# Shared `small` PSUM bank schedule moved by one step across the attention iteration, with the max and context turns reordered on TensorE, ScalarE and VectorE

A Trainium2 kernel in raw Bass, reviewed for correctness before it was run.

## The reference

~~~python
import numpy as np
import jax
import jax.numpy as jnp
def _softmax(x, axis=-1):
    return jax.nn.softmax(x, axis=axis)
def _gelu(x):
    return jax.nn.gelu(x, approximate=True)
def _silu(x):
    return jax.nn.silu(x)
def _sigmoid(x):
    return jax.nn.sigmoid(x)
def _layernorm(x, axis=-1, eps=1e-05):
    m = jnp.mean(x, axis=axis, keepdims=True)
    v = jnp.var(x, axis=axis, keepdims=True)
    return (x - m) / jnp.sqrt(v + eps)
def _scatter_add(tgt, idx, src, axis=0):
    return tgt.at[idx].add(src)
def _segment_sum(src, seg, n):
    return jax.ops.segment_sum(src, seg, n)
kernel_name = 'mk_seq_preln_d1_jaxref_r8_7bbbba'
def setup_inputs(seed: int=0):
    np.random.seed(seed)
    _w = jnp.asarray
    def _L0_attn_setup():
        import jax, jax.numpy as jnp
        import numpy as np
        EMBED_DIM = 128
        NUM_HEADS = 16
        HEAD_DIM = EMBED_DIM // NUM_HEADS
        LORA_R = 8
        ALPHA = 1.0
        B, S = (2, 256)
        def lora_linear(x, W, b, A, Bm):
            return x @ W.T + b + x @ A.T @ Bm.T * (ALPHA / LORA_R)
        key = jax.random.key(seed)
        ks = jax.random.split(key, 20)
        d = {'x': jax.random.normal(ks[0], (B, S, EMBED_DIM), dtype=jnp.float32)}
        names = ['q', 'k', 'v', 'o']
        i = 1
        for n in names:
            d['W' + n] = jax.random.normal(ks[i], (EMBED_DIM, EMBED_DIM), jnp.float32) * 0.02
            i += 1
            d['b' + n] = jnp.zeros((EMBED_DIM,), jnp.float32)
            d['A' + n] = jax.random.normal(ks[i], (LORA_R, EMBED_DIM), jnp.float32) * 0.02
            i += 1
            d['B' + n] = jax.random.normal(ks[i], (EMBED_DIM, LORA_R), jnp.float32) * 0.02
            i += 1
        d['rezero'] = jnp.zeros((1,), jnp.float32) + 0.1
        return d
    _L0_attn_in = _L0_attn_setup()
    def _L0_ffn_setup():
        import jax, jax.numpy as jnp
        import numpy as np
        B, T, C = (4, 256, 128)
        E, H, K = (8, 256, 2)
        key = jax.random.key(seed)
        ks = jax.random.split(key, 7)
        s_in = 1.0 / np.sqrt(C)
        s_hid = 1.0 / np.sqrt(H)
        return {'x': jax.random.normal(ks[0], (B, T, C), dtype=jnp.float32), 'gate_w': jax.random.uniform(ks[1], (C, E), jnp.float32, -s_in, s_in), 'gate_b': jnp.zeros((E,), jnp.float32), 'w1': jax.random.uniform(ks[2], (E, C, H), jnp.float32, -s_in, s_in), 'b1': jax.random.uniform(ks[3], (E, H), jnp.float32, -s_in, s_in), 'w2': jax.random.uniform(ks[4], (E, H, C), jnp.float32, -s_hid, s_hid), 'b2': jax.random.uniform(ks[5], (E, C), jnp.float32, -s_hid, s_hid)}
    _L0_ffn_in = _L0_ffn_setup()
    _d = {'L0_attn_x': _L0_attn_in['x'], 'L0_attn_Wq': _L0_attn_in['Wq'], 'L0_attn_bq': _L0_attn_in['bq'], 'L0_attn_Aq': _L0_attn_in['Aq'], 'L0_attn_Bq': _L0_attn_in['Bq'], 'L0_attn_Wk': _L0_attn_in['Wk'], 'L0_attn_bk': _L0_attn_in['bk'], 'L0_attn_Ak': _L0_attn_in['Ak'], 'L0_attn_Bk': _L0_attn_in['Bk'], 'L0_attn_Wv': _L0_attn_in['Wv'], 'L0_attn_bv': _L0_attn_in['bv'], 'L0_attn_Av': _L0_attn_in['Av'], 'L0_attn_Bv': _L0_attn_in['Bv'], 'L0_attn_Wo': _L0_attn_in['Wo'], 'L0_attn_bo': _L0_attn_in['bo'], 'L0_attn_Ao': _L0_attn_in['Ao'], 'L0_attn_Bo': _L0_attn_in['Bo'], 'L0_attn_rezero': _L0_attn_in['rezero'], 'L0_ffn_gate_w': _L0_ffn_in['gate_w'], 'L0_ffn_gate_b': _L0_ffn_in['gate_b'], 'L0_ffn_w1': _L0_ffn_in['w1'], 'L0_ffn_b1': _L0_ffn_in['b1'], 'L0_ffn_w2': _L0_ffn_in['w2'], 'L0_ffn_b2': _L0_ffn_in['b2']}
    _x0 = _d['L0_attn_x']
    _d['L0_attn_x'] = jax.random.normal(jax.random.fold_in(jax.random.key(seed), 1), (16, 512, 128), dtype=_x0.dtype)
    del _x0
    return _d
def reference(L0_attn_x, L0_attn_Wq, L0_attn_bq, L0_attn_Aq, L0_attn_Bq, L0_attn_Wk, L0_attn_bk, L0_attn_Ak, L0_attn_Bk, L0_attn_Wv, L0_attn_bv, L0_attn_Av, L0_attn_Bv, L0_attn_Wo, L0_attn_bo, L0_attn_Ao, L0_attn_Bo, L0_attn_rezero, L0_ffn_gate_w, L0_ffn_gate_b, L0_ffn_w1, L0_ffn_b1, L0_ffn_w2, L0_ffn_b2):
    def _L0_attn_ref(x, Wq, bq, Aq, Bq, Wk, bk, Ak, Bk, Wv, bv, Av, Bv, Wo, bo, Ao, Bo, rezero):
        import jax, jax.numpy as jnp
        import numpy as np
        EMBED_DIM = 128
        NUM_HEADS = 16
        HEAD_DIM = EMBED_DIM // NUM_HEADS
        LORA_R = 8
        ALPHA = 1.0
        B, S = (2, 256)
        def lora_linear(x, W, b, A, Bm):
            return x @ W.T + b + x @ A.T @ Bm.T * (ALPHA / LORA_R)
        bsz, seq_len, _ = x.shape
        Q = lora_linear(x, Wq, bq, Aq, Bq).reshape(bsz, seq_len, NUM_HEADS, HEAD_DIM)
        K = lora_linear(x, Wk, bk, Ak, Bk).reshape(bsz, seq_len, NUM_HEADS, HEAD_DIM)
        V = lora_linear(x, Wv, bv, Av, Bv).reshape(bsz, seq_len, NUM_HEADS, HEAD_DIM)
        scores = jnp.einsum('bqhd,bkhd->bhqk', Q, K) / np.sqrt(HEAD_DIM).astype(np.float32)
        slopes = 0.5 ** jnp.arange(NUM_HEADS, dtype=jnp.float32)
        pos = jnp.arange(seq_len, dtype=jnp.float32)
        rel = pos[None, :] - pos[:, None]
        scores = scores + slopes[None, :, None, None] * rel[None, None, :, :]
        attn = jax.nn.softmax(scores, axis=-1)
        out = jnp.einsum('bhqk,bkhd->bqhd', attn, V).reshape(bsz, seq_len, EMBED_DIM)
        out = lora_linear(out, Wo, bo, Ao, Bo)
        return x + rezero * out
    def _L0_ffn_ref(x, gate_w, gate_b, w1, b1, w2, b2):
        import jax, jax.numpy as jnp
        import numpy as np
        B, T, C = (4, 256, 128)
        E, H, K = (8, 256, 2)
        b, t, c = x.shape
        xf = x.reshape(b * t, c)
        logits = xf @ gate_w + gate_b
        probs = jax.nn.softmax(logits, axis=-1)
        gates, expert_idx = jax.lax.top_k(probs, K)
        h = jax.nn.relu(jnp.einsum('nc,ech->neh', xf, w1) + b1)
        expert_out = jnp.einsum('neh,ehc->nec', h, w2) + b2
        onehot = jax.nn.one_hot(expert_idx, E, dtype=xf.dtype)
        weights = jnp.einsum('nk,nke->ne', gates, onehot)
        out = jnp.einsum('ne,nec->nc', weights, expert_out)
        return out.reshape(b, t, c)
    x = L0_attn_x
    x = x + _L0_attn_ref(_layernorm(x, axis=-1), L0_attn_Wq, L0_attn_bq, L0_attn_Aq, L0_attn_Bq, L0_attn_Wk, L0_attn_bk, L0_attn_Ak, L0_attn_Bk, L0_attn_Wv, L0_attn_bv, L0_attn_Av, L0_attn_Bv, L0_attn_Wo, L0_attn_bo, L0_attn_Ao, L0_attn_Bo, L0_attn_rezero)
    x = x + _L0_ffn_ref(_layernorm(x, axis=-1), L0_ffn_gate_w, L0_ffn_gate_b, L0_ffn_w1, L0_ffn_b1, L0_ffn_w2, L0_ffn_b2)
    return x
_drawn_inputs = setup_inputs
def setup_inputs(seed=0):
    import zlib
    import numpy as np
    out = dict(_drawn_inputs(seed))
    spreads = {'L0_attn_bq': (0.0, 0.8),
     'L0_attn_bk': (0.0, 2.0),
     'L0_attn_bv': (0.0, 0.8),
     'L0_attn_bo': (0.0, 2.0),
     'L0_ffn_gate_b': (0.0, 0.562)}
    factors = {'L0_attn_Wq': 8.0,
     'L0_attn_Aq': 52.527,
     'L0_attn_Bq': 53.173,
     'L0_attn_Wk': 8.0,
     'L0_attn_Ak': 43.313,
     'L0_attn_Bk': 42.931,
     'L0_attn_Wv': 8.0,
     'L0_attn_Av': 64.0,
     'L0_attn_Bv': 64.0,
     'L0_attn_Wo': 8.0,
     'L0_attn_Ao': 64.0,
     'L0_attn_Bo': 64.0,
     'L0_ffn_b1': 31.439,
     'L0_ffn_b2': 8.0,
     'L0_ffn_w1': 3.036}
    for name, (base, spread) in spreads.items():
        noise = np.random.default_rng([zlib.crc32(name.encode()), seed]).standard_normal(out[name].shape)
        drawn = base * np.exp(spread * noise) if base else spread * noise
        out[name] = jnp.asarray(drawn.astype(out[name].dtype))
    for name, factor in factors.items():
        out[name] = (out[name] * factor).astype(out[name].dtype)
    return out
~~~

## The kernel before

This version passed the check below.

Parts that the change does not touch are left out, as marked.

~~~python
from contextlib import ExitStack
import concourse.bass as bass
from concourse import mybir
F32 = mybir.dt.float32
F32R = mybir.dt.float32r
I32 = mybir.dt.int32
ALU = mybir.AluOpType
ACT = mybir.ActivationFunctionType
AX_X = mybir.AxisListType.X
P = 128
B = 16
S = 512
C = 128
H = 16
D = C // H
R = 8
E = 8
F = 256
TOP = 2
QT = S // P
G = 4
J = H // G
STEPS = G * QT
TILES = STEPS * J
FC = F // P
EPS = 1e-5
LORA_SCALE = 1.0 / R
QK_SCALE = float(1.0 / (D ** 0.5))
RSQRT_SEED = float(0x5F3759DF)
TURN = 2
PRING = 2
SRING = 3
GH = G // 2
PART_ROWS = J * D
POS_ROW = 3 * PART_ROWS
MAX_ROW = POS_ROW + 2 * J
ALL_ROWS = MAX_ROW + 2 * J
STACK_DMAS = 3 + 3 * J
MAX_DMAS = 16 * 2
NEWTON = 3
CTX_STEPS = (6, 7, 8, 11)
def hold(eng, sem, value, held):
    need(eng, sem, value)
    eng.sem_inc(held, 1)
class Trip:
    def __init__(self, eng, reg):
        self.eng, self.reg, self.gained = eng, reg, {}
    def since(self, sem, per_trip):
        key = (sem.name, per_trip)
        if key not in self.gained:
            self.gained[key] = self.eng.snap(self.reg * per_trip)
        return self.gained[key]
def need(eng, sem, value):
    if isinstance(value, tuple):
        trip, per_trip, plus = value
        assert plus > 0
        with eng.register() as target:
            eng.reg_add(target, trip.since(sem, per_trip), plus)
            eng.wait_ge(sem, target)
    elif value > 0:
        eng.wait_ge(sem, value)
def count(it, per, plus, turn=TURN):
    trip, c = it
    return per * c + plus if trip is None else (trip, turn * per, per * c + plus)
def later(it, n):
    return (it[0], it[1] + n)
def small_uses(i):
    if i == -1:
        return ["xn0", "q0", "k0", "v0", "xn1", "q1", "k1", "maxA"]
    if i == B:
        return ["ctx0", "ctx1", "ctx2", "ctx3", "attn", "out"]
    names = ["maxB"]
    if i + 1 < B:
        names += ["v"]
    if i + 2 < B:
        names += ["xn", "q", "k"]
    if i >= 1:
        names += ["ctx0", "ctx1", "ctx2"]
    if i + 1 < B:
        names += ["maxA"]
    if i >= 1:
        names += ["ctx3", "attn", "out"]
    return names
def small_count(it, name):
    trip, c = it
    n = sum(len(small_uses(i)) for i in range(-1, c)) + small_uses(c).index(name)
    return n if trip is None else (trip, TURN * len(small_uses(TURN)), n)
def then(value, n):
    return value[:2] + (value[2] + n,) if isinstance(value, tuple) else value + n
def chain(eng, step):
    eng.sem_clear(step)
    n = [0]
    def link(ins):
        n[0] += 1
        ins.then_inc(step, 1)
        eng.wait_ge(step, n[0])
    return link
def attention(nc, ctx, d, X1, shared):
    def sb(name, shape, dt=F32):
        return ctx.enter_context(nc.sbuf_tensor(name, shape, dt))
    def sem(name):
        return ctx.enter_context(nc.semaphore(name))
    ident = shared["ident"]
    WT = sb("WT", [P, 4, C])
    LA = shared["LA"]
    LB = sb("LB", [R, 4, C])
    qk_bias = sb("qk_bias", [P, 2])
    bv_all = sb("bv_all", [P, C])
    bo_all = sb("bo_all", [P, C])
    rezero = sb("rezero", [P, 1])
    zeros = sb("zeros", [P, 1])
    x_in = shared["x_in"]
    stats = sb("stats", [P, QT, 6])
    mv = sb("mv", [P, QT, 2])
    nr = sb("nr", [P, 4, QT])
    xn = shared["xn"]
    xnT = shared["xnT"]
    qk_full = shared["qk_full"]
    qk_hi = shared["qk_hi"]
    qk_lo = shared["qk_lo"]
    Qst = [sb(f"Qst{m}", [P, G, S], F32R) for m in range(TURN)]
    Kst = [shared["room"], sb("Kst1", [P, J, G, S], F32R)]
    V32 = [sb(f"V32_{m}", [P, QT, H, 32]) for m in range(TURN)]
    w1 = V32[0][:, :, :, :].rearrange("p q h n -> p (q h n)").rearrange("p (e f) -> p e f", f=F)
    rowmax = sb("rowmax", [P, 2, 2 * J, QT])
    nm_hi = [sb(f"nm_hi{h}", [2 * J * QT, P], F32R) for h in range(2)]
    nm_lo = [sb(f"nm_lo{h}", [2 * J * QT, P], F32R) for h in range(2)]
    probs = shared["probs"]
    ctxT = [sb(f"ctxT{m}", [P, G, S]) for m in range(TURN)]
    inv = sb("inv", [P, QT, H])
    attn = sb("attn", [P, QT, C])
    attnT = sb("attnT", [P, S])
    k_aug = [probs[32 * h:32 * h + ALL_ROWS - POS_ROW, :, :, :] for h in range(2)]
    q_aug = probs[64:64 + MAX_ROW - POS_ROW, 0, :, :]
    PS = shared["PS"]
    def ring(b, k):
        return (TILES * (b[1] % TURN) + k) % SRING
    def freed(b, k):
        at = ring(b, k)
        if k >= SRING:
            return count(b, TILES, k - SRING + 1)
        before = (None, b[1] + 1)
        last = max(n for n in range(TILES) if ring(before, n) == at)
        return count(b, TILES, last + 1 - TILES)
    sc_bank = lambda b, k: PS[:, ring(b, k), :]
    LAST_BANKS = (0, 1, 3, 4, 5)
    def st_bank(b, k):
        if b == (None, B - 1):
            return PS[:, LAST_BANKS[k % len(LAST_BANKS)], :]
        return PS[:, SRING + ring(b, k), :]
    def st_freed(b, k):
        if b != (None, B - 1):
# ... lines 153 to 191 left out
    def xn_turned(it):
        trip, c = it
        if trip is None and c < 2:
            return then(small_count((None, -1), f"xn{c}"), 1)
        return then(small_count(later(it, -2), "xn"), 1)
    def projected(it, name):
        trip, c = it
        if trip is None and c < 2:
            return then(small_count((None, -1), f"{name}{c}"), 1)
        return then(small_count(later(it, -2), name), 1)
# ... lines 202 to 214 left out
    TRIPS = (B - 4) // TURN
    def head_of(k):
        return (k + 2) % J
    def attention_sync(sp):
# ... lines 219 to 245 left out
        def place_negmax(it, half):
            m = it[1] % TURN
            turned = (later(it, -1), "maxA") if half == 0 else (it, "maxB")
            need(sp, small_emptied, then(small_count(*turned), 1))
            for n, part in enumerate((nm_hi[half], nm_lo[half])):
# ... lines 251 to 292 left out
    def attention_gpsimd(pool):
        pool.memset(Kst[0][0:POS_ROW, :, :, :].bitcast(F32), 0.0).then_inc(k_clear[0], 1)
        def layer_norm(it):
# ... lines 296 to 311 left out
            need(pool, normalised, count(it, 1, 1))
            if it[0] is None and it[1] == 0:
                pool.wait_ge(bias_ready, 1)
            X = rows_of(it)
# ... lines 316 to 318 left out
        def split(it):
            m = it[1] % TURN
            for t in range(2):
                hold(pool, small_emptied, projected(it, "qk"[t]), pool_held)
                if t == 0 and it[1] >= 1:
                    for half in range(2):
                        hold(pool, stacked[half], count(it, 16 * STACK_DMAS, 0), pool_held)
# ... lines 326 to 353 left out
    def attention_tensor(pe, prepare):
# ... lines 355 to 367 left out
        def project_v(it, name):
# ... lines 369 to 372 left out
            filled(last)
        def turn_max(it, b, half, name):
            need(pe, max_taken, count(b, TILES, TILES // 2 * (half + 1)))
            fill(it, name)
            filled(pe.transpose(small[0:2 * J * QT, 0:P], rowmax[:, half, :, :].rearrange("p n q -> p (n q)"),
                                ident[:, :]))
        def turn_ctx(it, b, q, name):
            need(pe, ctx_copied, count(b, G, G))
            fill(it, name)
            m = b[1] % TURN
            for g in range(G):
                last = pe.transpose(small[:, g * P:(g + 1) * P], ctxT[m][:, g, q * P:(q + 1) * P], ident[:, :])
            filled(last)
        def turn_attn(it):
            fill(it, "attn")
            for q in range(QT):
                last = pe.transpose(small[:, q * P:(q + 1) * P], attn[:, q, :], ident[:, :])
            filled(last)
        def project_o(it):
            fill(it, "out")
            for q in range(QT):
                last = pe.matmul(small[:, q * P:(q + 1) * P], attnT[:, q * P:(q + 1) * P], WT[:, 3, :],
                                 start=True, stop=True)
            filled(last)
        def score(b, k):
            s, j = k // J, k % J
            g, q = s // QT, s % QT
            m = b[1] % TURN
            need(pe, max_taken, freed(b, k))
            pe.matmul(sc_bank(b, k), Qst[m][0:MAX_ROW, g, q * P:(q + 1) * P], Kst[m][0:MAX_ROW, j, g, :],
                      start=True, stop=True).then_inc(scores_ready, 1)
        def score_t(b, k):
            s, j = k // J, head_of(k)
            g, q = s // QT, s % QT
            m = b[1] % TURN
            need(pe, probs_ready, st_freed(b, k))
            pe.matmul(st_bank(b, k), Kst[m][0:ALL_ROWS, j, g, q * P:(q + 1) * P], Qst[m][0:ALL_ROWS, g, :],
                      start=True, stop=True).then_inc(st_ready, 1)
        def weigh(b, s):
            g, q = s // QT, s % QT
            m = b[1] % TURN
            need(pe, probs_ready, count(b, TILES, J * (s + 1)))
            if q == 0:
                need(pe, ctx_copied, count(b, G, g))
            for j in range(J):
                last = pe.matmul(ctx_bank[32 * j:32 * j + 32, :], V32[m][:, q, G * g + j, :],
                                 probs[:, s % PRING, j, :], start=(q == 0), stop=(q == QT - 1))
            last.then_inc(probs_used, 1)
        pe.wait_ge(weights_in, 16 * 7)
        for n in range(4):
            last = pe.matmul(small[:, n * C:(n + 1) * C], LA[:, n, :], LB[:, n, :], start=True, stop=True)
        last.then_inc(lora_done, 1)
        pe.wait_ge(consts_ready, 16)
        pe.wait_ge(weights_ready, 3)
        first = (None, -1)
        for b in range(2):
            turn_xn(first, (None, b), f"xn{b}")
            project_qk(first, f"q{b}", 0)
            project_qk(first, f"k{b}", 1)
            if b == 0:
                project_v(first, "v0")
        pe.wait_ge(aug_placed, 16 * 3 * TURN)
        b0 = (None, 0)
        for k in range(TILES):
            if k % (TILES // 2) == 0:
                pe.wait_ge(stacked[k // (TILES // 2)], 16 * STACK_DMAS)
            score(b0, k)
            if k == TILES // 2 + 4:
                turn_max(first, b0, 0, "maxA")
        def iteration(it, i):
            ahead = i + 1 < B
            b1, b2 = later(it, 1), later(it, 2)
            for s in range(STEPS):
                if ahead and s % (STEPS // 2) == 0:
                    need(pe, stacked[s // (STEPS // 2)], count(b1, 16 * STACK_DMAS, 16 * STACK_DMAS))
                if s == 0:
                    turn_max(it, it, 1, "maxB")
                    need(pe, negmax_placed[0], count(it, MAX_DMAS, MAX_DMAS))
                if s == 8:
                    need(pe, negmax_placed[1], count(it, MAX_DMAS, MAX_DMAS))
                if s == 2 and ahead:
                    project_v(it, "v")
                if i + 2 < B:
                    if s == 3:
                        turn_xn(it, b2, "xn")
                    if s == 4:
                        project_qk(it, "q", 0)
                    if s == 5:
                        project_qk(it, "k", 1)
                if i >= 1:
                    if s in CTX_STEPS:
                        q = CTX_STEPS.index(s)
                        turn_ctx(it, later(it, -1), q, f"ctx{q}")
                    if s == 12:
                        turn_attn(it)
                    if s == 13:
                        project_o(it)
                if s == 9 and ahead:
                    turn_max(it, b1, 0, "maxA")
                for j in range(J):
                    if ahead:
                        score(b1, J * s + j)
                    score_t(it, J * s + j)
                if s >= 1:
                    weigh(it, s - 1)
                elif i >= 1:
                    weigh(later(it, -1), STEPS - 1)
                if not ahead:
                    prepare(s)
        schedule(pe, iteration)
        last = (None, B - 1)
        weigh(last, STEPS - 1)
        end = (None, B)
        def tail(e):
            if e < QT:
                turn_ctx(end, last, e, f"ctx{e}")
            if e == QT:
                turn_attn(end)
            if e == QT + 1:
                project_o(end)
        return tail
    def attention_scalar(act, prepare):
        act.dma_start(ident[:, :], d["ident"]).then_inc(consts_ready, 16)
        def exp_tile(b, k):
            s, j = k // J, head_of(k)
            need(act, st_ready, count(b, TILES, k + 1))
            if k % J == 0:
                need(act, probs_used, count(b, STEPS, s - PRING + 1))
            act.activation(probs[:, s % PRING, j, :], st_bank(b, k), ACT.Exp).then_inc(probs_ready, 1)
        def copy_ctx(b, g):
            need(act, probs_used, count(b, STEPS, QT * (g + 1)))
            act.activation(ctxT[b[1] % TURN][:, g, :], ctx_bank, ACT.Copy).then_inc(ctx_copied, 1)
        def copy_small(it, name, out):
            need(act, small_filled, then(small_count(it, name), 1))
            act.activation(out, small, ACT.Copy).then_inc(small_emptied, 1)
        def copy_qk(it, b, name, t):
            need(act, small_filled, then(small_count(it, name), 1))
            need(act, qk_split, count(b, 2, t - 1))
            act.activation(qk_full[t][:, :], small, ACT.Identity, bias=qk_bias[:, t:t + 1],
                           scale=QK_SCALE if t == 0 else 1.0).then_inc(small_emptied, 1)
        def negate_max(it, b, half, name):
            need(act, small_filled, then(small_count(it, name), 1))
            need(act, negmax_placed[half], count(b, MAX_DMAS, 0))
            act.activation(nm_hi[half][:, :], small[0:2 * J * QT, 0:P], ACT.Copy, scale=-1.0).then_inc(negmax_hi, 1)
        act.wait_ge(consts_ready, 16)
        act.activation(zeros[:, :], ident[:, 0:1], ACT.Exp)
        act.wait_ge(weights_ready, 3)
        first = (None, -1)
        for b in range(2):
            copy_small(first, f"xn{b}", xnT[:, :])
            copy_qk(first, (None, b), f"q{b}", 0)
            copy_qk(first, (None, b), f"k{b}", 1)
        act.dma_start(shared["w2"][:, :, :, :], d["w2"].rearrange("e (k p) c -> p e k c", p=P)).then_inc(experts_in, 16)
        act.dma_start(shared["b1"][:, :], d["b1T"]).then_inc(experts_in, 16)
        negate_max(first, (None, 0), 0, "maxA")
        act.wait_ge(aug_placed, 16 * 3 * TURN)
        def iteration(it, i):
            b1, b2 = later(it, 1), later(it, 2)
            for s in range(STEPS):
                for j in range(J):
                    if j == 1:
                        if s >= 1 and s % QT == 1 and s > 1:
                            copy_ctx(it, s // QT - 1)
                        if s == 1 and i >= 1:
                            copy_ctx(later(it, -1), G - 1)
                    if j == 2:
                        if s == 0:
                            negate_max(it, it, 1, "maxB")
                        if i + 2 < B:
                            if s == 3:
                                copy_small(it, "xn", xnT[:, :])
                            if s == 4:
                                copy_qk(it, b2, "q", 0)
                            if s == 5:
                                copy_qk(it, b2, "k", 1)
                        if s == 9 and i + 1 < B:
                            negate_max(it, b1, 0, "maxA")
                        if s == 12 and i >= 1:
                            copy_small(it, "attn", attnT[:, :])
                    exp_tile(it, J * s + j)
                if i == B - 1:
                    prepare(s)
        schedule(act, iteration)
        copy_ctx((None, B - 1), G - 1)
        def tail(e):
            if e == QT:
                copy_small((None, B), "attn", attnT[:, :])
        return tail
    def attention_vector(dve, prepare):
        def statistics(it):
            dve.sem_clear(stats_step)
            need(dve, x_loaded, count(it, 16, 16))
            need(dve, xn_ready, count(it, 1, 0))
            for q in range(QT):
                last = dve.bn_stats(stats[:, q, :], x_in[:, q, :])
            last.then_inc(stats_step, 1)
            dve.wait_ge(stats_step, 1)
            for q in range(QT):
                last = dve.bn_aggr(mv[:, q, :], stats[:, q:q + 1, :])
            last.then_inc(stats_ready, 1)
        def take_max(b, k):
            s, j = k // J, k % J
            g, q = s // QT, s % QT
            need(dve, scores_ready, count(b, TILES, k + 1))
            col = 2 * j + g % 2
            dve.reduce_max(rowmax[:, g // 2, col, q:q + 1], sc_bank(b, k), AX_X).then_inc(max_taken, 1)
        def place_v(it, b, name):
            need(dve, small_filled, then(small_count(it, name), 1))
            m = b[1] % TURN
            need(dve, probs_used, count(b, STEPS, -STEPS))
            dve.tensor_tensor(V32[m][:, :, :, 0:D], small.rearrange("p (q h d) -> p q h d", q=QT, d=D),
                              bv_all[:, :].rearrange("p (h d) -> p h d", d=D).unsqueeze(1)
                              .to_broadcast([P, QT, H, D]), ALU.add).then_inc(small_emptied, 1)
        def negmax_rest(it, b, half, name):
            need(dve, negmax_hi, count(b, 2, half + 1))
            dve.scalar_tensor_tensor(out=nm_lo[half][:, :], in0=small[0:2 * J * QT, 0:P], scalar=-1.0,
                                     in1=nm_hi[half][:, :].bitcast(F32), op0=ALU.mult, op1=ALU.subtract)\
               .then_inc(small_emptied, 1)
        def scale_ctx(it, b, q, name):
            dve.sem_clear(inv_ready)
            need(dve, small_filled, then(small_count(it, name), 1))
            heads = small.rearrange("p (h r) -> p h r", r=32)
            dve.reciprocal(inv[:, q, :], heads[:, :, D]).then_inc(inv_ready, 1)
            dve.wait_ge(inv_ready, 1)
            dve.tensor_tensor(attn[:, q, :].rearrange("p (h d) -> p h d", d=D), heads[:, :, 0:D],
                              inv[:, q, :].unsqueeze(2).to_broadcast([P, H, D]), ALU.mult)\
               .then_inc(small_emptied, 1)
        def add_out(it, b):
            need(dve, small_filled, then(small_count(it, "out"), 1))
            X = rows_of(b)
            dve.tensor_tensor(X, small.rearrange("p (q c) -> p q c", q=QT), X, ALU.add).then_inc(small_emptied, 1)
        first = (None, -1)
        statistics((None, 0))
        dve.wait_ge(weights_in, 16 * 7)
        dve.wait_ge(lora_done, 1)
        dve.scalar_tensor_tensor(out=WT[:, :, :], in0=small.rearrange("p (n c) -> p n c", n=4), scalar=LORA_SCALE,
                                 in1=WT[:, :, :], op0=ALU.mult, op1=ALU.add).then_inc(weights_ready, 1)
        dve.tensor_scalar(bo_all[:, :], bo_all[:, :], rezero[:, 0:1], None, ALU.mult).then_inc(bias_ready, 1)
        dve.wait_ge(weights_ready, 1)
        dve.tensor_scalar(WT[:, 3, :], WT[:, 3, :], rezero[:, 0:1], None, ALU.mult).then_inc(weights_ready, 1)
        dve.tensor_scalar(qk_bias[:, 0:1], qk_bias[:, 0:1], QK_SCALE, None, ALU.mult).then_inc(weights_ready, 1)
        dve.memset(Kst[1][0:POS_ROW, :, :, :].bitcast(F32), 0.0).then_inc(k_clear[1], 1)
        for t in range(2):
            need(dve, small_emptied, then(small_count(first, f"{'qk'[t]}0"), 1))
            dve.tensor_copy(qk_hi[t][:, :], qk_full[t][:, :]).then_inc(first_hi, 1)
            dve.wait_ge(first_hi, t + 1)
            dve.tensor_tensor(qk_lo[t][:, :], qk_full[t][:, :], qk_hi[t][:, :].bitcast(F32), ALU.subtract)\
               .then_inc(qk_split, 1)
            if t == 0:
                statistics((None, 1))
        dve.wait_ge(v_clear, 2 * TURN)
        place_v(first, (None, 0), "v0")
        for k in range(TILES):
            if k == TILES // 4:
                statistics((None, 2))
            take_max((None, 0), k)
            if k == TILES // 2 + 6:
                negmax_rest(first, (None, 0), 0, "maxA")
        def iteration(it, i):
            b1 = later(it, 1)
            for s in range(STEPS):
                for j in range(J):
                    if j == 2:
                        if s == 1:
                            negmax_rest(it, it, 1, "maxB")
                        if s == 2 and i + 1 < B:
                            place_v(it, later(it, 1), "v")
                        if i >= 1:
                            if s in CTX_STEPS:
                                q = CTX_STEPS.index(s)
                                scale_ctx(it, later(it, -1), q, f"ctx{q}")
                            if s == 13:
                                add_out(it, later(it, -1))
                        if s == 10 and i + 1 < B:
                            negmax_rest(it, b1, 0, "maxA")
                        if s == 4 and i + 3 < B:
                            statistics(later(it, 3))
                    if i + 1 < B:
                        take_max(b1, J * s + j)
                if i == B - 1:
                    prepare(s)
        schedule(dve, iteration)
        end, last = (None, B), (None, B - 1)
        def tail(e):
            if e < QT:
                scale_ctx(end, last, e, f"ctx{e}")
            if e == QT + 2:
                add_out(end, last)
        return tail
    return attention_sync, attention_gpsimd, attention_tensor, attention_scalar, attention_vector
def experts(nc, ctx, d, X1, shared, out):
    def sb(name, shape, dt=F32):
        return ctx.enter_context(nc.sbuf_tensor(name, shape, dt))
    def sem(name):
        return ctx.enter_context(nc.semaphore(name))
    ident, PS, w1_hi, w1_lo, w2, b1 = (shared[n] for n in ("ident", "PS", "w1_hi", "w1_lo", "w2", "b1"))
    HRING, HTRING, YRING = 4, PRING * J // FC, 2
    gate_w = sb("gate_w", [P, E])
    gate_b = sb("gate_b", [P, E])
    b2 = sb("b2", [E, C])
    stats = sb("f_stats", [P, QT, 6])
    mv = sb("f_mv", [P, QT, 2])
    nr = sb("f_nr", [P, 4, QT])
    xn, xT, x_hi, x_lo = (shared[n] for n in ("xn", "xnT", "qk_hi", "qk_lo"))
    hT = shared["probs"][:, :, :, :].rearrange("p a (b k) n -> p (a b) k n", k=FC)
    logits = sb("logits", [P, QT, E])
    tiny = sb("tiny", [P, 3, QT])
    free = shared["x_in"][:, :, :].rearrange("p q c -> p (q c)")
    beats = free[:, 0:QT * E * E].rearrange("p (q e o) -> p q e o", q=QT, e=E)
    gates = free[:, QT * E * E:QT * E * (E + 2)].rearrange("p (n q e) -> p n q e", n=2, e=E)
    rank = sb("rank", [P, QT, E])
    weight = [sb(f"weight{m}", [P, QT, E]) for m in range(2)]
    weightT = shared["LA"][:, :, :].rearrange("r n c -> r (n c)")
    acc = [t[:, :].rearrange("p (q c) -> p q c", q=QT) for t in shared["qk_full"]]
    small = PS[:, 2, :]
    h_bank = lambda n: PS[:, (0, 1, 3, 4)[n % HRING], :]
    y_bank = lambda n: PS[:, (5, 6)[n % YRING], :]
    gate_in = sem("gate_in")
    stats_step = sem("f_stats_step")
    stats_ready = sem("f_stats_ready")
    pool_step = sem("f_pool_step")
    pool_held = sem("f_pool_held")
    logits_ready = sem("logits_ready")
    xn_ready = sem("f_xn_ready")
    small_filled = sem("f_small_filled")
    small_emptied = sem("f_small_emptied")
    x_hi_ready = sem("x_hi_ready")
    x_lo_ready = sem("x_lo_ready")
    exps_ready = sem("exps_ready")
    gate_step = sem("gate_step")
    weight_ready = sem("weight_ready")
    hidden_ready = sem("hidden_ready")
    hT_ready = sem("hT_ready")
    y_ready = sem("y_ready")
    y_added = sem("y_added")
    stored = [sem(f"stored{m}") for m in range(2)]
    beats_clear = sem("beats_clear")
    SMALL = ("xn", "logits", "weight", "bias")
    BIAS_AFTER = 3
    HID = E * FC
    def at(it, per, plus):
        return count(it, per, plus, turn=2)
    def rows_of(it):
        trip, c = it
        if trip is None:
            return X1[:, QT * c:QT * (c + 1), :]
# ... lines 719 to 819 left out
    def experts_vector(dve):
        def statistics(it):
            dve.sem_clear(stats_step)
            X = rows_of(it)
            need(dve, xn_ready, at(it, 1, 0))
            for q in range(QT):
                last = dve.bn_stats(stats[:, q, :], X[:, q, :])
            last.then_inc(stats_step, 1)
            dve.wait_ge(stats_step, 1)
            for q in range(QT):
                last = dve.bn_aggr(mv[:, q, :], stats[:, q:q + 1, :])
            last.then_inc(stats_ready, 1)
        def wide(x):
            return x.unsqueeze(2).to_broadcast([P, QT, E])
        def gate_logits(it):
            link = chain(dve, gate_step)
            need(dve, small_filled, then(small_at(it, "logits"), 1))
            dve.tensor_tensor(logits[:, :, :], small[:, 0:QT * E].rearrange("p (q e) -> p q e", e=E),
                              gate_b[:, :].unsqueeze(1).to_broadcast([P, QT, E]), ALU.add)\
               .then_inc(small_emptied, 1)
            need(dve, small_emptied, then(small_at(it, "logits"), 1))
            link(dve.reduce_max(tiny[:, 0, :], logits[:, :, :], AX_X))
            dve.tensor_tensor(logits[:, :, :], logits[:, :, :], wide(tiny[:, 0, :]), ALU.subtract)\
               .then_inc(logits_ready, 1)
        def gate_probs(it):
            link = chain(dve, gate_step)
            need(dve, exps_ready, at(it, 1, 1))
            link(dve.reduce_sum(tiny[:, 1, :], gates[:, 0, :, :], AX_X))
            link(dve.reciprocal(tiny[:, 2, :], tiny[:, 1, :]))
            link(dve.tensor_tensor(gates[:, 1, :, :], gates[:, 0, :, :], wide(tiny[:, 2, :]), ALU.mult))
        def gate_rank(it):
            p = gates[:, 1, :, :]
            link = chain(dve, gate_step)
            for o in range(E):
                if o + 1 < E:
                    last = dve.tensor_tensor(beats[:, :, o + 1:E, o], p[:, :, o:o + 1].to_broadcast([P, QT, E - o - 1]),
                                             p[:, :, o + 1:E], ALU.is_ge)
                if o > 0:
                    last = dve.tensor_tensor(beats[:, :, 0:o, o], p[:, :, o:o + 1].to_broadcast([P, QT, o]),
                                             p[:, :, 0:o], ALU.is_gt)
            link(last)
            link(dve.reduce_sum(rank[:, :, :], beats[:, :, :, :], AX_X))
            dve.scalar_tensor_tensor(out=weight[it[1] % 2][:, :, :], in0=rank[:, :, :], scalar=float(TOP) - 0.5,
                                     in1=p, op0=ALU.is_lt, op1=ALU.mult).then_inc(weight_ready, 1)
        def add_bias(it):
            m = it[1] % 2
            need(dve, small_filled, then(small_at(it, "bias"), 1))
            need(dve, y_added, at(it, E, BIAS_AFTER))
            dve.tensor_tensor(acc[m][:, :, :], small.rearrange("p (q c) -> p q c", q=QT), acc[m][:, :, :], ALU.add)\
               .then_inc(small_emptied, 1)
        def add_expert(it, e):
            m = it[1] % 2
            need(dve, y_ready, at(it, E, e + 1))
            if e == 0:
                need(dve, weight_ready, at(it, 1, 1))
                need(dve, stored[m], (it[0], 16, 16 * (it[1] // 2)) if it[0] else 16 * (it[1] // 2))
            elif e == BIAS_AFTER:
                need(dve, small_emptied, then(small_at(it, "bias"), 1))
            else:
                need(dve, y_added, at(it, E, e))
            before = acc[m] if e else rows_of(it)
            for q in range(QT):
                last = dve.scalar_tensor_tensor(out=acc[m][:, q, :], in0=y_bank(e)[:, q * C:(q + 1) * C],
                                                scalar=weight[m][:, q, e:e + 1], in1=before[:, q, :],
                                                op0=ALU.mult, op1=ALU.add)
            last.then_inc(y_added, 1)
        first = (None, 0)
        def prepare(s):
            if s == 4:
                statistics(first)
            if s == 14:
                dve.memset(beats[:, :, :, :], 0.0).then_inc(beats_clear, 1)
                dve.wait_ge(beats_clear, 1)
                dve.wait_ge(gate_in, 48)
                statistics(later(first, 1))
                gate_logits(first)
                gate_probs(first)
                gate_rank(first)
        def batch(it, i):
            nxt = later(it, 1)
            for e in range(E):
                if i == 0:
                    tail_of[0](e)
                if e >= 1:
                    add_expert(it, e - 1)
                elif i >= 1:
                    add_expert(later(it, -1), E - 1)
                if e == BIAS_AFTER:
                    add_bias(it)
                if i + 1 < B:
                    if e == 5 and i + 2 < B:
                        statistics(later(it, 2))
                    if e == 6:
                        gate_logits(nxt)
                    if e == 7:
                        gate_probs(nxt)
                        gate_rank(nxt)
        def run(tail):
            tail_of.append(tail)
            schedule(dve, batch)
            add_expert((None, B - 1), E - 1)
        tail_of = []
        return prepare, run
    def experts_tensor(pe):
        def filled(ins):
            ins.then_inc(small_filled, 1)
        def turn_xn(it):
            need(pe, xn_ready, at(it, 1, 1))
            need(pe, small_emptied, small_at(it, "xn"))
            for q in range(QT):
                last = pe.transpose(small[:, q * P:(q + 1) * P], xn[:, q, :], ident[:, :])
            filled(last)
        def gate(it):
            need(pe, small_emptied, small_at(it, "logits"))
            for q in range(QT):
                last = pe.matmul(small[:, q * E:(q + 1) * E], xT[:, q * P:(q + 1) * P], gate_w[:, :],
                                 start=True, stop=True)
            filled(last)
        def turn_weight(it):
            need(pe, weight_ready, at(it, 1, 1))
            need(pe, small_emptied, small_at(it, "weight"))
            for q in range(QT):
                last = pe.transpose(small[0:E, q * P:(q + 1) * P], weight[it[1] % 2][:, q, :], ident[:, :])
            filled(last)
        def bias(it):
            need(pe, small_emptied, small_at(it, "bias"))
            for q in range(QT):
                last = pe.matmul(small[:, q * P:(q + 1) * P], weightT[:, q * P:(q + 1) * P], b2[:, :],
                                 start=True, stop=True)
            filled(last)
        def hidden(it, e):
            m = it[1] % 2
            for c in range(FC):
                n = FC * e + c
                need(pe, hT_ready, at(it, HID, n - HRING + 1))
                cols = slice(c * P, (c + 1) * P)
                pe.matmul(h_bank(n), w1_hi[:, e, cols], x_hi[m][:, :], start=True, stop=False)
                pe.matmul(h_bank(n), w1_hi[:, e, cols], x_lo[m][:, :], start=False, stop=False)
                pe.matmul(h_bank(n), w1_lo[:, e, cols], x_hi[m][:, :], start=False, stop=True)\
                  .then_inc(hidden_ready, 1)
        def expert_out(it, e):
# ... lines 961 to 1002 left out
def layer(nc, d, out):
    with ExitStack() as ctx:
        def sb(name, shape, dt=F32):
            return ctx.enter_context(nc.sbuf_tensor(name, shape, dt))
        X1 = sb("X1", [P, B * QT, C])
        shared = {
# ... lines 1009 to 1019 left out
            "PS": ctx.enter_context(nc.psum_tensor("PS", [P, 8, S], F32)),
            "experts_in": ctx.enter_context(nc.semaphore("experts_in")),
            "w1_split": ctx.enter_context(nc.semaphore("w1_split")),
            "ident_ready": ctx.enter_context(nc.semaphore("ident_ready")),
# ... lines 1024 to 1062 left out
def kernel(**inputs):
# ... lines 1064 to 1087 left out
    for name, a in arrays.items():
        sent["in_" + name] = np.ascontiguousarray(a)
        d[name] = nc.dram_tensor("in_" + name, a.shape, mybir.dt.from_np(a.dtype), kind="ExternalInput").ap()
    out = nc.dram_tensor("out", (B, S, C), F32, kind="ExternalOutput").ap()
# ... lines 1092 to 1095 left out
~~~

## The change

The change re-spaces the transposes and projections that take turns in the one `small` PSUM bank during each batch's sixteen steps. The `maxB` turn, the V, x, Q and K work, the attention turn and the output projection each move one step later, and the context turns move to steps 7, 8, 11 and 12, with `maxA` between the second and third. `small_uses`, the three engines' step tests and the gating preparation on VectorE are moved together so that the fill and empty counts still agree. The aim is a smoother start to each iteration, with no `small` turn competing in step 0.

~~~diff
--- before.py
+++ after.py
@@ -37,9 +37,9 @@
 ALL_ROWS = MAX_ROW + 2 * J
 STACK_DMAS = 3 + 3 * J
 MAX_DMAS = 16 * 2
 NEWTON = 3
-CTX_STEPS = (6, 7, 8, 11)
+CTX_STEPS = (7, 8, 11, 12)
 def hold(eng, sem, value, held):
     need(eng, sem, value)
     eng.sem_inc(held, 1)
 class Trip:
@@ -74,13 +74,13 @@
         names += ["v"]
     if i + 2 < B:
         names += ["xn", "q", "k"]
     if i >= 1:
-        names += ["ctx0", "ctx1", "ctx2"]
+        names += ["ctx0", "ctx1"]
     if i + 1 < B:
         names += ["maxA"]
     if i >= 1:
-        names += ["ctx3", "attn", "out"]
+        names += ["ctx2", "ctx3", "attn", "out"]
     return names
 def small_count(it, name):
     trip, c = it
     n = sum(len(small_uses(i)) for i in range(-1, c)) + small_uses(c).index(name)
@@ -444,29 +444,30 @@
             b1, b2 = later(it, 1), later(it, 2)
             for s in range(STEPS):
                 if ahead and s % (STEPS // 2) == 0:
                     need(pe, stacked[s // (STEPS // 2)], count(b1, 16 * STACK_DMAS, 16 * STACK_DMAS))
+                if s == 1:
+                    turn_max(it, it, 1, "maxB")
                 if s == 0:
-                    turn_max(it, it, 1, "maxB")
                     need(pe, negmax_placed[0], count(it, MAX_DMAS, MAX_DMAS))
                 if s == 8:
                     need(pe, negmax_placed[1], count(it, MAX_DMAS, MAX_DMAS))
-                if s == 2 and ahead:
+                if s == 3 and ahead:
                     project_v(it, "v")
                 if i + 2 < B:
-                    if s == 3:
+                    if s == 4:
                         turn_xn(it, b2, "xn")
-                    if s == 4:
+                    if s == 5:
                         project_qk(it, "q", 0)
-                    if s == 5:
+                    if s == 6:
                         project_qk(it, "k", 1)
                 if i >= 1:
                     if s in CTX_STEPS:
                         q = CTX_STEPS.index(s)
                         turn_ctx(it, later(it, -1), q, f"ctx{q}")
-                    if s == 12:
+                    if s == 13:
                         turn_attn(it)
-                    if s == 13:
+                    if s == 14:
                         project_o(it)
                 if s == 9 and ahead:
                     turn_max(it, b1, 0, "maxA")
                 for j in range(J):
@@ -535,20 +536,20 @@
                             copy_ctx(it, s // QT - 1)
                         if s == 1 and i >= 1:
                             copy_ctx(later(it, -1), G - 1)
                     if j == 2:
-                        if s == 0:
+                        if s == 1:
                             negate_max(it, it, 1, "maxB")
                         if i + 2 < B:
-                            if s == 3:
+                            if s == 4:
                                 copy_small(it, "xn", xnT[:, :])
-                            if s == 4:
+                            if s == 5:
                                 copy_qk(it, b2, "q", 0)
-                            if s == 5:
+                            if s == 6:
                                 copy_qk(it, b2, "k", 1)
                         if s == 9 and i + 1 < B:
                             negate_max(it, b1, 0, "maxA")
-                        if s == 12 and i >= 1:
+                        if s == 13 and i >= 1:
                             copy_small(it, "attn", attnT[:, :])
                     exp_tile(it, J * s + j)
                 if i == B - 1:
                     prepare(s)
@@ -632,21 +633,21 @@
             b1 = later(it, 1)
             for s in range(STEPS):
                 for j in range(J):
                     if j == 2:
-                        if s == 1:
+                        if s == 2:
                             negmax_rest(it, it, 1, "maxB")
-                        if s == 2 and i + 1 < B:
+                        if s == 3 and i + 1 < B:
                             place_v(it, later(it, 1), "v")
                         if i >= 1:
                             if s in CTX_STEPS:
                                 q = CTX_STEPS.index(s)
                                 scale_ctx(it, later(it, -1), q, f"ctx{q}")
-                            if s == 13:
+                            if s == 14:
                                 add_out(it, later(it, -1))
                         if s == 10 and i + 1 < B:
                             negmax_rest(it, b1, 0, "maxA")
-                        if s == 4 and i + 3 < B:
+                        if s == 5 and i + 3 < B:
                             statistics(later(it, 3))
                     if i + 1 < B:
                         take_max(b1, J * s + j)
                 if i == B - 1:
@@ -886,9 +887,9 @@
         first = (None, 0)
         def prepare(s):
             if s == 4:
                 statistics(first)
-            if s == 14:
+            if s == 15:
                 dve.memset(beats[:, :, :, :], 0.0).then_inc(beats_clear, 1)
                 dve.wait_ge(beats_clear, 1)
                 dve.wait_ge(gate_in, 48)
                 statistics(later(first, 1))
~~~

## The check

The check is the build for the chip, then a run in the instruction-level simulator with its race detector on. The run must end, and the outputs must be finite and agree with the reference within bounds. The ways it can end:

A. it passes
B. a data race: two accesses to the same memory (SBUF, PSUM or DRAM) that nothing orders, a PSUM bank conflict among them
C. a semaphore race: a wait that different increments can meet, or an increment or clear that is not ordered with a wait and can change what the wait sees
D. deadlock or hang: instructions wait on each other for ever, whether the build finds the cycle, the simulator stops, or the run times out
E. NaN or inf turns up in an output or on the way
F. wrong values: finite, but they differ from the reference by more than the check allows
G. a read of memory that was never written or still holds another tile's data, or an access out of bounds
H. the build refuses the kernel: no space, an operand or instruction that the hardware rules do not allow, or a check of the builder such as low-precision accumulation
I. the chip stops the program with an error

## The review, before the run

**Order in `small`.** TensorE now fills maxB(1), v(3), xn(4), q(5), k(6), ctx0(7), ctx1(8), maxA(9), ctx2(11), ctx3(12), attn(13), out(14). `small_uses` lists the same order, still 12 entries in a steady iteration, so the `TURN * len(small_uses(TURN))` stride holds. The edge lists also match the step tests: i=0 has no ctx, i=14 has no xn/q/k, and i=15 has neither v nor maxA.

**Consumers.** Each fill waits for the previous empty. Each empty sits at the same step as its fill, or one later for `negmax_rest` (2 and 10). ScalarE takes maxB at step 1, j==2, after `copy_ctx` at j==1, which needs only the weigh at the end of TensorE's step 0. No cycle there.

**Deadlock.** With VectorE stopped at step 2, j==2, ten maxima of b1 are taken. TensorE can run through k=11, and ScalarE needs only step 1. `negmax_placed[1]` is needed at step 8, and maxB empties at step 2. `statistics` at step 5 still follows `negmax_rest`. The gating preparation at step 15 follows `add_out` at 14, which needs ScalarE's step 13. The hidden `prepare` bodies on ScalarE and TensorE would have to wait unusually early to close a cycle.

**SBUF reuse.**
- `xnT`: `project_v` at 3 precedes `turn_xn` at 4 on TensorE, and ScalarE's copy waits for that later fill. Safe.
- `rowmax[:, 1]`: read at step 1 and rewritten from step 8, after VectorE passed `negmax_rest`. Safe.
- `V32`: `place_v` still waits on `probs_used`. Safe.
- `ctxT`, `attn`, `attnT`: ordered by the `small` counts and `ctx_copied`. Safe.
- `nm_hi`, `nm_lo`: guarded by `negmax_placed` and `negmax_hi`. Safe.

**Score banks at the start of the last batch: least trust.** For b = 15, `st_bank` uses `LAST_BANKS = (0, 1, 3, 4, 5)`. Banks 0 and 1 belong to the score ring and are read by VectorE in `take_max`.

For batch 15, `ring` is (64 + k) % 3. Tile 61 is in bank 2, tile 62 in bank 0 and tile 63 in bank 1. The last score, k=63, waited for `freed` = 61 maxima, which covers tiles 0 to 60 only. When iteration 14 ends on TensorE, tiles 62 and 63 may still be waiting for, or inside, `reduce_max`.

In iteration 15, step 0, `score_t(15, 0)` writes bank 0 and `score_t(15, 1)` writes bank 1. Their only wait is `need(pe, probs_ready, st_freed(b, k))`. That semaphore is raised by ScalarE's exps, and no exp that can run before these two writes depends on VectorE reaching tile 62 or 63.

The other wait in step 0, `negmax_placed[0]`, follows from maxA. That proves only 32 maxima of batch 15 and a VectorE position of step 10 in iteration 14. `ahead` is false, so there is no `stacked` wait and no `score`. `weigh(14, 15)` comes after the four `score_t` calls.

Before the change, `turn_max(it, it, 1, "maxB")` ran at step 0 ahead of `score_t`. Its `need(pe, max_taken, count(b, TILES, TILES // 2 * (half + 1)))` required all 64 maxima, which freed banks 0 and 1. It now runs at step 1, after TensorE has written both banks.

The omitted body of `st_freed` supplies a value for `probs_ready`, so it cannot restore an order on `max_taken`. This leaves a TensorE write against a VectorE read of the same PSUM bytes. The Trainium skill's "PSUM — Partial Sum Buffer" page says such an overlap in one bank and quadrant is an error, not something the hardware arbitrates.

Earlier iterations are safe: `score_t` stays in banks 3 to 5 there.

**Numerics, shapes and build.** No operand or shape changes.

Chances: A 8, B 84, C 2, D 3, E 0.5, F 1.5, G 0.5, H 0.3, I 0.2.

Forecast: B

## The result

The version failed with a data race.

~~~text
PsumBankConflict: PSUM bank conflict (core 0): PE WRITE(PS) and the earlier DVE READ(PS) both use PSUM bank 0, partitions 0-31, and nothing orders them: the earlier instruction is DVE instruction #1333 and engine PE is only synchronized with DVE instructions through #1331. Two engines may not access one 2048-byte PSUM bank within the same 32-partition quadrant at the same time, reads included and whether or not their bytes overlap (here partitions 0-127 on DVE and 0-127 on PE): the bank is one single-ported RAM per partition and the hardware does not arbitrate. On trn2 the NEFF runs to completion and NRT reports TRAINIUM_NC_ERROR_TYPE_PSUM_COLLISION (NRT_EXEC_COMPLETED_WITH_ERR, code 1004), a colliding read can return corrupted data and a colliding Activation or DVE write is mostly dropped; measured for every pairing of a PE write, an Activation read or write and a DVE read or write in one block, clean across quadrants and across banks. Order the two with a semaphore wait, or put them on different banks. (neuron-cc's scheduler fences such pairs, in a pass concourse does not run; Tile serializes the accesses to each PSUM bank.)
Prior Instruction I-8550 : DVE TensorReduce wait:S[scores_ready]>=1023 out=[dt.float32@rowmax_set+55:[[64, 128], [1, 1]]] in=[dt.float32@PS_set:[[4096, 128], [1, 512]]] op=AluOpType.max axis=AxisListType.X  update:S[max_taken]++1
Current Instruction I-3971 :  PE Matmult wait:S[probs_ready]>=957 out=[dt.float32@PS_set:[[4096, 128], [1, 512]]] in=[dt.float32r@Qst1_set:[[2048, 112], [1, 512]], dt.float32r@Kst1_set+4096:[[8192, 112], [1, 128]]] start_tensor_calc=True stop_tensor_calc=True tile_size=(128, 128) tile_position=(0, 0)  update:S[st_ready]++1
~~~

## The repair

A later version passed the same check. Against the failing version:

~~~diff
--- before.py
+++ after.py
@@ -441,18 +441,20 @@
                 turn_max(first, b0, 0, "maxA")
         def iteration(it, i):
             ahead = i + 1 < B
             b1, b2 = later(it, 1), later(it, 2)
             for s in range(STEPS):
                 if ahead and s % (STEPS // 2) == 0:
                     need(pe, stacked[s // (STEPS // 2)], count(b1, 16 * STACK_DMAS, 16 * STACK_DMAS))
                 if s == 1:
                     turn_max(it, it, 1, "maxB")
+                if s == 0 and not ahead:
+                    need(pe, max_taken, TILES * B)
                 if s == 0:
                     need(pe, negmax_placed[0], count(it, MAX_DMAS, MAX_DMAS))
                 if s == 8:
                     need(pe, negmax_placed[1], count(it, MAX_DMAS, MAX_DMAS))
                 if s == 3 and ahead:
                     project_v(it, "v")
                 if i + 2 < B:
                     if s == 4:
                         turn_xn(it, b2, "xn")
~~~

## Why

The fault is the move of one line pair on TensorE. Before the change, `turn_max(it, it, 1, "maxB")` stood under `if s == 0:`, ahead of the step's `score_t` calls. After it, the call stands under `if s == 1:`. The call opens with `need(pe, max_taken, count(b, TILES, TILES // 2 * (half + 1)))`. With b = 15 and half = 1 that is 64 * 15 + 64 = 1024, so TensorE waited there for every row maximum of batch 15.

The last batch needs that wait in step 0. `st_bank` gives it `LAST_BANKS = (0, 1, 3, 4, 5)`, and banks 0 and 1 belong to the score ring that `take_max` reads.

**The reader.** The prior instruction waits for `S[scores_ready]>=1023`. `take_max` waits for 64 * 15 + k + 1, so k = 62. `ring` gives (64 * 1 + 62) % 3 = 0, which is bank 0.

**The writer.** The current instruction reads `Kst1_set+4096` over 112 partitions. `ALL_ROWS` is 112, so this is `score_t` on an odd batch. Each j of `Kst1` spans G * S = 2048 elements, so offset 4096 means j = 2, g = 0, q = 0. `head_of(0)` is 2, so k = 0. `LAST_BANKS[0]` is bank 0. Among odd batches only 15 sends `score_t` there.

**What orders them.** The matmul waits only for `S[probs_ready]>=957`, which ScalarE's exps raise. TensorE's last earlier wait on `max_taken` is in `score(b, 63)`: `freed` gives 64 * 15 + 63 - 3 + 1 = 1021, covering tiles 0 to 60. VectorE issues the reduces of tiles 60 to 63 back to back in step 15. If its instructions count one per reduce there, #1331 is tile 60 and #1333 is tile 62, as the message has it.

The other step-0 wait, `negmax_placed[0]`, reaches back only to `maxA`, whose `negmax_rest` VectorE runs at step 10. `ahead` is false, so no `score` or `stacked` wait adds anything. VectorE may therefore still be reading tile 62 when TensorE overwrites its bank.

**The repair.** Two added lines do the work: `if s == 0 and not ahead:` and `need(pe, max_taken, TILES * B)`. `TILES * B` is 1024, the same threshold the old position of `turn_max` imposed, now stated as a wait of its own ahead of the first `score_t` of the last batch. It covers tile 62 in bank 0 and tile 63 in bank 1, so it restores the missing order rather than silencing the check. It adds no cycle, since the scores those last reduces need were issued in the previous iteration, and the repaired version passed.

The repair leaves `maxB` at step 1 and all other moves in place. `CTX_STEPS`, the reordering in `small_uses`, the later V, x, Q and K work and the gating step at 15 therefore have nothing to do with the failure. In earlier iterations `score_t` uses banks 3 to 5, and `score` carries its own `freed` wait.

**Not settled.** The report names one conflict. `score_t` of k = 1 writes bank 1, where tile 63 lies ((64 + 63) % 3 = 1). By the same reading it was unordered too, but that pair was not run to a report. Whether the two accesses would overlap in time on a chip is not shown.

## On a chip

It can do harm on a chip if the two accesses meet: the Trainium skill's page "PSUM — Partial Sum Buffer" says the hardware does not arbitrate, the run ends with status 1004, and colliding reads mostly return wrong data; here the read is the one that feeds `rowmax`. The tool message agrees, saying that a colliding read can return corrupted data. Nothing shown tells how often VectorE would lag far enough for the overlap to happen.

## The review in hindsight

The review forecast B and named the pair the tool reported: `score_t(15, 0)` writing bank 0 against `reduce_max` of tile 62.

The deciding step was asking what else the moved call had been doing. The review noted that the `need` inside `turn_max` "required all 64 maxima, which freed banks 0 and 1", and checked every remaining wait in step 0 of the last iteration: `probs_ready`, `negmax_placed[0]`, and the absent `stacked` and `score` waits. Counting `freed` for k = 63 as 61 maxima fixed the gap at tiles 61 to 63, of which 62 and 63 lie in banks 0 and 1, which fits the #1331 and #1333 of the message.

It also handled the hidden `st_freed` soundly. Whatever value that function returns is a value of `probs_ready`, and, as the review noted, no exp that can run before `score_t(15, 0)` and `score_t(15, 1)` depends on VectorE reaching tile 62 or 63, so it cannot order those reduces. The message's `S[probs_ready]>=957` bears this out.

The clearances of the `small` order, SBUF reuse and deadlock are consistent with the repaired version, which keeps all those moves and passed.

## What to carry to other kernels

When a call that contains a semaphore wait is moved later, list every later access on that engine that relied on the wait, not only the call's own operands. Look hard at the first and last trips, where buffers or PSUM banks are assigned differently: here only the last batch wrote the score ring's banks from `score_t`. If a reuse depends on a wait inside an unrelated helper, put an explicit wait at the reuse, as the repair does. A guard on one semaphore (`probs_ready`) says nothing about another engine's readers, counted by another (`max_taken`), unless the engine that raises it has itself waited, directly or through others, for those readers.
